# Deeper ring of attention-weight tiles in the two multi-head graph-attention layers, borrowing idle feature buffers

A Trainium2 kernel in raw Bass, reviewed for correctness before it was run.

## The reference

~~~python
import numpy as np
import jax
import jax.numpy as jnp
def _softmax(x, axis=-1):
    return jax.nn.softmax(x, axis=axis)
def _gelu(x):
    return jax.nn.gelu(x, approximate=True)
def _silu(x):
    return jax.nn.silu(x)
def _sigmoid(x):
    return jax.nn.sigmoid(x)
def _layernorm(x, axis=-1, eps=1e-5):
    m = jnp.mean(x, axis=axis, keepdims=True)
    v = jnp.var(x, axis=axis, keepdims=True)
    return (x - m) / jnp.sqrt(v + eps)
def _scatter_add(tgt, idx, src, axis=0):
    return tgt.at[idx].add(src)
def _segment_sum(src, seg, n):
    return jax.ops.segment_sum(src, seg, n)
kernel_name = 'mk_adj_preln_d4_adj_128_148598'
def setup_inputs(seed: int = 0):
    np.random.seed(seed)
    _w = jnp.asarray
    def _rec_inputs():
        import jax
        import jax.numpy as jnp
        _gk = jax.random.key(seed)
        x = -0.000929 + 1 * jax.random.normal(jax.random.fold_in(_gk, 1), (8, 2048, 128), jnp.float32)
        _a = jax.random.bernoulli(jax.random.fold_in(_gk, 2), 0.00390625, (8, 2048, 2048))
        adj = _a.astype(jnp.int32)
        return x, adj
    x, adj = _rec_inputs()
    def _L0_gnn_setup():
        import jax, jax.numpy as jnp
        import numpy as np
        ALPHA = 0.2
        NEG = -9000000000000000.0
        key = jax.random.key(seed)
        ks = jax.random.split(key, 6)
        B, N, F, H, D = (16, 512, 128, 8, 32)
        x = jax.random.normal(ks[0], (B, N, F), dtype=jnp.float32)
        adj = jax.random.randint(ks[1], (B, N, N), 0, 2, dtype=jnp.int32)
        W1 = jax.random.normal(ks[2], (H, F, D), dtype=jnp.float32) * (1.414 * (6.0 / (F + D)) ** 0.5)
        a1 = jax.random.normal(ks[3], (H, 2 * D), dtype=jnp.float32) * 0.2
        W2 = jax.random.normal(ks[4], (H * D, F), dtype=jnp.float32) * (1.414 * (6.0 / (H * D + F)) ** 0.5)
        a2 = jax.random.normal(ks[5], (2 * F,), dtype=jnp.float32) * 0.2
        return {'x': x, 'adj': adj, 'W1': W1, 'a1': a1, 'W2': W2, 'a2': a2}
    _L0_gnn_all = _L0_gnn_setup()
    _L0_gnn_in = {k: v for k, v in _L0_gnn_all.items() if k in ('W1', 'a1', 'W2', 'a2', )}
    del _L0_gnn_all
    def _L1_gnn_setup():
        import jax, jax.numpy as jnp
        import numpy as np
        IN_F = 128
        OUT_F = 128
        EPS = 1e-05
        NEG = -1e+30
        key = jax.random.key(seed)
        ks = jax.random.split(key, 8)
        B, N = (2, 1024)
        h = jax.random.normal(ks[0], (B, N, IN_F), dtype=jnp.float32)
        adj = jax.random.randint(ks[1], (B, N, N), 0, 2, dtype=jnp.int32)
        s = (6.0 / (IN_F + OUT_F)) ** 0.5
        W_self = jax.random.uniform(ks[2], (IN_F, OUT_F), jnp.float32, -s, s)
        W_neigh = jax.random.uniform(ks[3], (IN_F, OUT_F), jnp.float32, -s, s)
        b_self = jnp.zeros((OUT_F,), jnp.float32)
        b_neigh = jnp.zeros((OUT_F,), jnp.float32)
        gamma = jnp.ones((OUT_F,), jnp.float32)
        beta = jnp.zeros((OUT_F,), jnp.float32)
        return {'h': h, 'adj': adj, 'W_self': W_self, 'b_self': b_self, 'W_neigh': W_neigh, 'b_neigh': b_neigh, 'gamma': gamma, 'beta': beta}
    _L1_gnn_all = _L1_gnn_setup()
    _L1_gnn_in = {k: v for k, v in _L1_gnn_all.items() if k in ('W_self', 'b_self', 'W_neigh', 'b_neigh', 'gamma', 'beta', )}
    del _L1_gnn_all
    def _L2_gnn_setup():
        import jax, jax.numpy as jnp
        import numpy as np
        B, N, IN_DIM, OUT_DIM, HEADS = (8, 2048, 128, 128, 4)
        HEAD_DIM = OUT_DIM // HEADS
        NEG_BIG = -9000000000000000.0
        key = jax.random.key(seed)
        k1, k2, k3, k4 = jax.random.split(key, 4)
        h = jax.random.normal(k1, (B, N, IN_DIM), dtype=jnp.float32)
        A = jax.random.randint(k2, (B, N, N), 0, 2, dtype=jnp.int32)
        w_bound = (6.0 / (IN_DIM + OUT_DIM)) ** 0.5
        W = jax.random.uniform(k3, (IN_DIM, OUT_DIM), minval=-w_bound, maxval=w_bound, dtype=jnp.float32)
        a_bound = (6.0 / (2 * HEAD_DIM + 1)) ** 0.5
        a = jax.random.uniform(k4, (2 * HEAD_DIM, 1), minval=-a_bound, maxval=a_bound, dtype=jnp.float32)
        return {'h': h, 'A': A, 'W': W, 'a': a}
    _L2_gnn_all = _L2_gnn_setup()
    _L2_gnn_in = {k: v for k, v in _L2_gnn_all.items() if k in ('W', 'a', )}
    del _L2_gnn_all
    def _L3_gnn_setup():
        import jax, jax.numpy as jnp
        import numpy as np
        BATCH, SEQ, D_IN, D_OUT = (32, 1024, 128, 128)
        NEG_SLOPE = 0.1
        key = jax.random.key(seed)
        k1, k2, k3, k4 = jax.random.split(key, 4)
        nodes = jax.random.normal(k1, (BATCH, SEQ, D_IN), dtype=jnp.float32)
        adjacent = jax.random.randint(k2, (BATCH, SEQ, SEQ), 0, 2, dtype=jnp.int32)
        W = jax.random.normal(k3, (D_IN, D_OUT), dtype=jnp.float32) / np.sqrt(D_IN)
        B = jax.random.normal(k4, (D_IN, D_OUT), dtype=jnp.float32) / np.sqrt(D_IN)
        return {'nodes': nodes, 'adjacent': adjacent, 'W': W, 'B': B}
    _L3_gnn_all = _L3_gnn_setup()
    _L3_gnn_in = {k: v for k, v in _L3_gnn_all.items() if k in ('W', 'B', )}
    del _L3_gnn_all
    return {
        "x": x,
        "adj": adj,
        "L0_gnn_W1": _L0_gnn_in["W1"],
        "L0_gnn_a1": _L0_gnn_in["a1"],
        "L0_gnn_W2": _L0_gnn_in["W2"],
        "L0_gnn_a2": _L0_gnn_in["a2"],
        "L1_gnn_W_self": _L1_gnn_in["W_self"],
        "L1_gnn_b_self": _L1_gnn_in["b_self"],
        "L1_gnn_W_neigh": _L1_gnn_in["W_neigh"],
        "L1_gnn_b_neigh": _L1_gnn_in["b_neigh"],
        "L1_gnn_gamma": _L1_gnn_in["gamma"],
        "L1_gnn_beta": _L1_gnn_in["beta"],
        "L2_gnn_W": _L2_gnn_in["W"],
        "L2_gnn_a": _L2_gnn_in["a"],
        "L3_gnn_W": _L3_gnn_in["W"],
        "L3_gnn_B": _L3_gnn_in["B"],
    }
def reference(x, adj, L0_gnn_W1, L0_gnn_a1, L0_gnn_W2, L0_gnn_a2, L1_gnn_W_self, L1_gnn_b_self, L1_gnn_W_neigh, L1_gnn_b_neigh, L1_gnn_gamma, L1_gnn_beta, L2_gnn_W, L2_gnn_a, L3_gnn_W, L3_gnn_B):
    import jax
    import jax.numpy as jnp
    def _L0_gnn_ref(x, adj, W1, a1, W2, a2):
        import jax, jax.numpy as jnp
        import numpy as np
        ALPHA = 0.2
        NEG = -9000000000000000.0
        mask = adj > 0
        h = jnp.einsum('bnf,hfd->bhnd', x, W1)
        D = h.shape[-1]
        f1 = jnp.einsum('bhnd,hd->bhn', h, a1[:, :D])
        f2 = jnp.einsum('bhnd,hd->bhn', h, a1[:, D:])
        e = jax.nn.leaky_relu(f1[..., :, None] + f2[..., None, :], ALPHA)
        e = jnp.where(mask[:, None, :, :], e, NEG)
        att = jax.nn.softmax(e, axis=-1)
        hp = jnp.einsum('bhij,bhjd->bhid', att, h)
        hp = jax.nn.elu(hp)
        B, H, N, Dh = hp.shape
        xc = hp.transpose(0, 2, 1, 3).reshape(B, N, H * Dh)
        h2 = jnp.einsum('bnk,kc->bnc', xc, W2)
        C = h2.shape[-1]
        g1 = jnp.einsum('bnc,c->bn', h2, a2[:C])
        g2 = jnp.einsum('bnc,c->bn', h2, a2[C:])
        e2 = jax.nn.leaky_relu(g1[:, :, None] + g2[:, None, :], ALPHA)
        e2 = jnp.where(mask, e2, NEG)
        att2 = jax.nn.softmax(e2, axis=-1)
        hp2 = jnp.einsum('bij,bjc->bic', att2, h2)
        return jax.nn.elu(hp2) + x
    def _L1_gnn_ref(h, adj, W_self, b_self, W_neigh, b_neigh, gamma, beta):
        import jax, jax.numpy as jnp
        import numpy as np
        IN_F = 128
        OUT_F = 128
        EPS = 1e-05
        NEG = -1e+30
        dtype = h.dtype
        N = adj.shape[-1]
        eye = jnp.eye(N, dtype=dtype)
        adj_ns = adj.astype(dtype) * (1.0 - eye)
        mask = adj_ns > 0
        cand = jnp.where(mask[..., None], h[:, None, :, :], jnp.asarray(NEG, dtype))
        mx = cand.max(axis=2)
        has_neigh = mask.any(axis=-1, keepdims=True)
        neigh_agg = jnp.where(has_neigh, mx, h)
        self_feat = jnp.einsum('bnf,fo->bno', h, W_self) + b_self
        neigh_feat = jnp.einsum('bnf,fo->bno', neigh_agg, W_neigh) + b_neigh
        out = self_feat + neigh_feat
        mu = out.mean(axis=-1, keepdims=True)
        var = out.var(axis=-1, keepdims=True)
        out = (out - mu) * jax.lax.rsqrt(var + EPS) * gamma + beta
        return jax.nn.relu(out)
    def _L2_gnn_ref(h, A, W, a):
        import jax, jax.numpy as jnp
        import numpy as np
        B, N, IN_DIM, OUT_DIM, HEADS = (8, 2048, 128, 128, 4)
        HEAD_DIM = OUT_DIM // HEADS
        NEG_BIG = -9000000000000000.0
        batch, n, _ = h.shape
        Wh = (h @ W).reshape(batch, n, HEADS, HEAD_DIM).transpose(2, 0, 1, 3)
        Wh1 = Wh @ a[:HEAD_DIM, :]
        Wh2 = Wh @ a[HEAD_DIM:, :]
        e = Wh1 + jnp.swapaxes(Wh2, 2, 3)
        e = jnp.where(e > 0, e, 0.2 * e)
        e = jnp.where(A[None] > 0, e, NEG_BIG)
        attn = jax.nn.softmax(e, axis=-1)
        h_prime = attn @ Wh
        h_prime = h_prime.transpose(1, 2, 0, 3).reshape(batch, n, OUT_DIM)
        return h_prime
    def _L3_gnn_ref(nodes, adjacent, W, B):
        import jax, jax.numpy as jnp
        import numpy as np
        BATCH, SEQ, D_IN, D_OUT = (32, 1024, 128, 128)
        NEG_SLOPE = 0.1
        mask = (adjacent != 0).astype(nodes.dtype)
        counts = mask.sum(axis=1)
        pooled = jnp.einsum('boi,bod->bid', mask, nodes)
        pooled = jnp.where(counts[..., None] > 0, pooled / jnp.maximum(counts, 1.0)[..., None], jnp.zeros((), dtype=nodes.dtype))
        updated = nodes @ B + pooled @ W
        return jax.nn.leaky_relu(updated, negative_slope=NEG_SLOPE)
    h = jnp.maximum(_layernorm(x, axis=-1), 0.0)
    x = x + _L0_gnn_ref(h, adj, L0_gnn_W1, L0_gnn_a1, L0_gnn_W2, L0_gnn_a2)
    h = jnp.maximum(_layernorm(x, axis=-1), 0.0)
    x = x + _L1_gnn_ref(h, adj, L1_gnn_W_self, L1_gnn_b_self, L1_gnn_W_neigh, L1_gnn_b_neigh, L1_gnn_gamma, L1_gnn_beta)
    h = jnp.maximum(_layernorm(x, axis=-1), 0.0)
    x = x + _L2_gnn_ref(h, adj, L2_gnn_W, L2_gnn_a)
    h = jnp.maximum(_layernorm(x, axis=-1), 0.0)
    x = x + _L3_gnn_ref(h, adj, L3_gnn_W, L3_gnn_B)
    return x
_drawn_inputs = setup_inputs
def setup_inputs(seed=0):
    import zlib
    import numpy as np
    out = dict(_drawn_inputs(seed))
    spreads = {'L1_gnn_b_self': (0.0, 0.731),
     'L1_gnn_b_neigh': (0.0, 0.7),
     'L1_gnn_gamma': (1.0, 0.2),
     'L1_gnn_beta': (0.0, 0.378)}
    factors = {'L2_gnn_a': 2.821}
    for name, (base, spread) in spreads.items():
        noise = np.random.default_rng([zlib.crc32(name.encode()), seed]).standard_normal(out[name].shape)
        drawn = base * np.exp(spread * noise) if base else spread * noise
        out[name] = jnp.asarray(drawn.astype(out[name].dtype))
    for name, factor in factors.items():
        out[name] = (out[name] * factor).astype(out[name].dtype)
    return out
~~~

## The kernel before

This version passed the check below.

Parts that the change does not touch are left out, as marked.

~~~python
from contextlib import ExitStack
import concourse.bass as bass
from concourse import mybir
ALU = mybir.AluOpType
ACT = mybir.ActivationFunctionType
AX = mybir.AxisListType.X
F8 = mybir.dt.float8e4
F32, BF16, F16 = mybir.dt.float32, mybir.dt.bfloat16, mybir.dt.float16
U8, U32, I32 = mybir.dt.uint8, mybir.dt.uint32, mybir.dt.int32
P = 128
EPS = 1e-5
SLOPE = 0.2
SLOPE3 = 0.1
GQ, GD = 40.0, 10.0
KEYS = 8
ONE8 = 56
LOADS = 14
class Layer:
    def __init__(self, name, H, D, KB):
        self.name, self.H, self.D, self.KB = name, H, D, KB
        self.C = D + 1
        self.width = max(self.C, 128)
        self.per_bank = 512 // self.width
def build(nc, x, adj, W1, a1, W2, a2, Wself, bself, Wneigh, bneigh, gamma, beta, WC, aC, W3, B3, out):
    B, N, F = x.shape
    T = N // P
    LA = Layer("gat_heads", W1.shape[0], W1.shape[2], 1)
    LB = Layer("gat_out", 1, F, W1.shape[0] * W1.shape[2] // P)
    LC = Layer("gat_mid", 4, WC.shape[1] // 4, 1)
    HIDDEN = LA.H * LA.D
    KW = N + KEYS
    SP3 = 3 * F + 2
    ROUNDS = B * T * N // KEYS
    SHARE = 2 * T // LA.H
    LIST_ALL, LIST_LA, LIST_LC = (0, 4), (0, 2), (LA.H + 1, 3)
    LIST_LB, LIST_L3 = LA.H, T - 1
    END_AT = 3
    assert LIST_LC[0] + LC.H // 2 * LIST_LC[1] == LIST_L3 and LA.H // 2 * LIST_ALL[1] == T
    with ExitStack() as ctx:
        def sb(name, shape, dt=F32):
            return ctx.enter_context(nc.sbuf_tensor(name, shape, dt))
        def sem(name):
            return ctx.enter_context(nc.semaphore(name))
        A = sb("A", [P, T, N], U8)
        AT = sb("AT", [P, T, N], U8)
        X = sb("X", [P, T, F])
# ... lines 47 to 51 left out
        G = sb("G", [P, KEYS, F])
# ... lines 53 to 100 left out
        cumf = sb("cumf", [1, T + 1])
        cum = sb("cum", [1, B * (T + 1)], I32)
        base = sb("base", [1, 1])
        keys8 = sb("keys8", [P, KEYS])
        found_idx = sb("found_idx", [P, KEYS], U32)
        stage_i32 = Rb[:, :, :].bitcast(I32)
        f1row, f2row = Pbuf[0:8, 0, :], Pbuf[0:8, 1, :]
        xc = xcbuf[:, :].rearrange("p (t c) -> p t c", t=T)
        Dg = xcbuf[:, T * F:T * F + T * F // 2].bitcast(BF16).rearrange("p (t c) -> p t c", t=T)
        stage_bf = Pbuf[:, 0, :].bitcast(BF16).rearrange("p (u n) -> p u n", u=2)
        PS3 = WHbuf[:, 0:T * SP3 // 2].bitcast(BF16).rearrange("p (t c) -> p t c", t=T)
        A8 = AT[:, :, :].bitcast(F8)
        Y = xcbuf[:, 0:T * F].rearrange("p (t f) -> p t f", t=T)
        Pflat = Pbuf[:, :, :].rearrange("p u n -> p (u n)")
        rest = Pbuf[:, 0, :].rearrange("p (t f) -> p t f", t=T)
        def WH(L):
            return WHbuf[:, 0:T * L.H * L.C].rearrange("p (t h c) -> p t h c", t=T, h=L.H)
        ps = ctx.enter_context(nc.psum_tensor("ps", [P, 8, 512], F32))
        psb = ps[:, :, :].rearrange("p b c -> p (b c)").bitcast(BF16).rearrange("p (b c) -> p b c", b=4)
        table = nc.dram_tensor("table", [N + 1, F], F32, kind="Internal").ap()
        x1 = nc.dram_tensor("x1", [B, P, T * F], F32, kind="Internal").ap()
        h1 = nc.dram_tensor("h1", [B, P, T * F], F32, kind="Internal").ap()
        bytes_A = nc.dram_tensor("bytes_A", [B * T, P, N], U8, kind="Internal").ap()
        bytes_AT = nc.dram_tensor("bytes_AT", [B * T, P, N], U8, kind="Internal").ap()
        lists = nc.dram_tensor("lists", [ROUNDS + 1, P, KEYS], U32, kind="Internal").ap()
        rrows = nc.dram_tensor("rrows", [3, 8, N], F32, kind="Internal").ap()
        w_in = sem("w_in")
        w_fold = sem("w_fold")
        cchain = sem("cchain")
        consts = sem("consts")
        ready = sem("ready")
        settled = sem("settled")
        zero_in = sem("zero_in")
        x_in = sem("x_in")
        x1_out = sem("x1_out")
        bytes_out = sem("bytes_out")
        x1_in = sem("x1_in")
# ... lines 138 to 149 left out
        S = {L: {k: sem(f"{L.name}_{k}") for k in (
# ... lines 151 to 178 left out
        M = {m: {k: sem(f"{m}_{k}") for k in ("T", "hT", "W", "ev", "y")} for m in ("sage", "pool")}
# ... lines 180 to 186 left out
        LN_CHAIN, PREP_CHAIN, LV_CHAIN, POOL_CHAIN, TREE = 7, 8, 12, 4, 10
        POST = {LA: 7, LB: 9, LC: 5}
        ACC_READ = 2
        MINNED = {LA: 5, LB: 6}
        P0 = {LA: 2 * T, LB: 0, LC: 2 * T}
        def plain(eng):
            eng.wait_ge(ready, 1)
        def settle(eng):
            eng.sem_inc(settled, 1)
        class Chain:
            def __init__(self, eng, s, start, total):
                self.eng, self.s, self.start, self.total, self.n = eng, s, start, total, 0
            def __call__(self, ins):
                self.n += 1
                ins.then_inc(self.s, 1)
                plain(self.eng)
                self.eng.wait_ge(self.s, self.start + self.n)
# ... lines 204 to 223 left out
        def _(sp):
# ... lines 225 to 241 left out
            def of(array, n):
                return array[bass.ds(n, 1)].rearrange("o p c -> (o p) c")
            def tile_of(buffer, t):
                return buffer[:, bass.ds(t, 1), :].rearrange("p o c -> p (o c)")
            def flat(buffer):
                return buffer[:, :, :].rearrange("p t f -> p (t f)")
            def exponentials(L, li, b):
                s = S[L]
# ... lines 250 to 253 left out
                sp.wait_ge(s["rst"], b * 16 + 16)
                settle(sp)
            def head_rows(L, li, b, hh):
                s = S[L]
                for u in range(2):
                    plain(sp)
                    sp.wait_ge(s["p"], (b * L.H + hh * 2 + (u + 1)) * T)
                    src = rrows[li, bass.ds(hh * 2 + u, 1), :].rearrange("o n -> (o n)")
                    sp.dma_start(Rb[:, u, :], src.partition_broadcast(P)).then_inc(s[f"rin{u}"], 16)
            def load(b, alone):
                with sp.Fori(0, T // 2) as tt:
                    for u in range(2):
# ... lines 266 to 268 left out
                        sp.wait_ge(cast_done, b * T + tt * 2 + (u + 1))
                        src = adj[bass.ds(b, 1), bass.ds(tt * (2 * P) + u * P, P), :].rearrange("o p n -> (o p) n")
                        sp.dma_start(stage_i32[:, u, :], src).then_inc(adj_in[u], 16)
            def first(b, alone):
                exponentials(LA, 0, b)
                plain(sp)
                sp.wait_ge(cast_done, b * T + (T + 2))
                sp.wait_ge(at_done, b * T + (T + 2))
                settle(sp)
                with sp.Fori(0, LA.H // 2) as hh:
                    head_rows(LA, 0, b, hh)
                    for k in range(SHARE):
                        sp.dma_start(of(bytes_A, b * T + hh * SHARE + k), tile_of(A, hh * SHARE + k)).then_inc(bytes_out, 16)
                        sp.dma_start(of(bytes_AT, b * T + hh * SHARE + k), tile_of(AT, hh * SHARE + k)).then_inc(bytes_out, 16)
                if not alone:
                    restore(b)
                exponentials(LB, 1, b)
                sp.dma_start(Rb[:, 0, :], rrows[1, 0, :].partition_broadcast(P)).then_inc(S[LB]["rin0"], 16)
                plain(sp)
                sp.wait_ge(ln[1]["h"], b * T + T)
                sp.dma_start(of(h1, b), flat(Hn)).then_inc(x1_out, 16)
                sp.dma_start(of(x1, b), flat(X)).then_inc(x1_out, 16)
                if not alone:
                    plain(sp)
                    sp.wait_ge(maxima, b)
                    settle(sp)
                sp.dma_start(table[1:N + 1, :].rearrange("(t p) f -> p t f", p=P), Hn[:, :, :]).then_inc(tab_in, 16)
                plain(sp)
                sp.wait_ge(tab_in, b * 16 + 16)
                sp.wait_ge(x1_out, b * 32 + 32)
                sp.wait_ge(bytes_out, b * (2 * T * 16) + 2 * T * 16)
                settle(sp)
            def restore(after):
                plain(sp)
                sp.wait_ge(out_done, after * 16)
                settle(sp)
                sp.dma_start(flat(Hn2), of(h1, after - 1)).then_inc(x1_in, 16)
                sp.dma_start(flat(X2), of(x1, after - 1)).then_inc(x1_in, 16)
            def second(b, alone):
                if alone:
                    restore(b + 1)
                with sp.Fori(0, T) as t:
                    sp.dma_start(tile_of(AT, t), of(bytes_AT, b * T + t)).then_inc(AT_in, 16)
                exponentials(LC, 2, b)
                with sp.Fori(0, LC.H // 2) as hh:
                    head_rows(LC, 2, b, hh)
                plain(sp)
                sp.wait_ge(S[LC]["p"], b * (LC.H * T) + LC.H * T + P0[LC])
                settle(sp)
                with sp.Fori(0, T) as t:
                    sp.dma_start(tile_of(AT, t), of(bytes_A, b * T + t)).then_inc(A_in, 16)
            def last_layer(b, following, alone):
                if following is not None:
                    load(following, False)
                plain(sp)
                sp.wait_ge(x_done, b + 1)
                sp.dma_start(out[bass.ds(b, 1)].rearrange("o (t p) f -> p (o t) f", p=P), X2[:, :, :]).then_inc(out_done, 16)
            sp.sem_inc(out_done, 16)
            pipeline(sp, load, first, second, last_layer)
            sp.wait_ge(out_done, B * 16 + 16)
        @block.gpsimd
        def _(pool):
            built = [0]
            def c(ins):
                built[0] += 1
                ins.then_inc(cchain, 1)
                pool.wait_ge(cchain, built[0])
            c(pool.memset(ones[:, :], 1.0))
            c(pool.memset(shiftq[:, :], GQ))
# ... lines 338 to 346 left out
            c(pool.affine_select(out=offdiag[:, :], in_=ones[:, :], compare_op=ALU.not_equal, fill=0.0, base=0,
                                 pattern=[[-1, P]], channel_multiplier=1))
            numbers = Rb[:, 0, :].bitcast(I32)
            c(pool.iota(numbers, [[1, N]], base=1, channel_multiplier=0))
            c(pool.tensor_copy(iota[:, :], numbers))
            c(pool.iota(tmpi[:, :], [[P, T]], base=1, channel_multiplier=1))
            pool.tensor_copy(selfidx[:, :], tmpi[:, :]).then_inc(consts, 1)
            def greater(v, a, b):
                v(pool.tensor_tensor(b, b, a, ALU.subtract))
                settle(pool)
                v(pool.tensor_scalar(b, b, 0.0, None, ALU.max))
                v(pool.tensor_tensor(a, a, b, ALU.add))
            def rows_of(r, slot, dst):
                plain(pool)
                pool.wait_ge(list_in, r * 16 + 32)
                pool.dma_start(idx[:, slot, :], lists[bass.ds(r, 1)].rearrange("o p k -> (o p) k")).then_inc(idx_in, 16)
                plain(pool)
                pool.wait_ge(idx_in, r * 16 + 16)
                settle(pool)
                for k in range(KEYS):
                    pool.indirect_dma_start(
                        out=dst[:, k, :], out_offset=None, in_=table,
                        in_offset=bass.IndirectOffsetOnAxis(ap=idx[:, slot, k:k + 1], axis=0)).then_inc(got[k], 16)
            def gather(b):
                plain(pool)
# ... lines 372 to 401 left out
        def _(act):
# ... lines 403 to 411 left out
            def prepare(L, b):
                s = S[L]
                with act.Fori(0, T // 2) as tt:
# ... lines 415 to 421 left out
                    for u in range(2):
# ... lines 423 to 425 left out
                        for k, row in enumerate((f1row, f2row)):
                            act.activation(row[0:L.H, bass.ds(tt * (2 * P) + u * P, P)],
                                           ps[0:L.H, 4 + u, k * P:(k + 1) * P], ACT.Copy).then_inc(s["row"], 1)
                plain(act)
                act.wait_ge(s["hs"], b + 1)
                act.activation(hsum[:, 0:L.H * L.C], ps[:, 6, 0:L.H * L.C], ACT.Copy).then_inc(s["hsc"], 1)
                plain(act)
                act.wait_ge(s["v"], b * PREP_CHAIN + 7)
# ... lines 434 to 436 left out
            def elu_exp(L, n):
                plain(act)
                act.wait_ge(S[L]["pv"], n * POST[L] + MINNED[L] + 2 * POST[L])
                E = Es if L is LA else xcbuf[:, 0:T * L.D]
                act.activation(E, E, ACT.Exp).then_inc(S[L]["e"], 1)
            def operands(m, b, results, following=None):
                with act.Fori(0, T // 2) as tt:
# ... lines 444 to 452 left out
                    if results:
                        for u in range(2):
                            plain(act)
                            act.wait_ge(M[m]["W"], b * T + tt * 2 + (u + 3))
                            act.activation(Y[:, bass.ds(tt * 2 + u, 1), :],
                                           ps[:, 2 + u, 0:F].rearrange("p (o f) -> p o f", o=1), ACT.Copy).then_inc(M[m]["ev"], 1)
            def store_lists(b, t):
                lo = act.value_load(cum[0:1, bass.ds(b * (T + 1) + t, 1)], min_val=0, max_val=ROUNDS)
# ... lines 461 to 465 left out
            def cast(b, tt):
                for u in range(2):
# ... lines 468 to 473 left out
                    act.activation(A[:, bass.ds(tt * 2 + u, 1), :], stage_i32[:, u, :].rearrange("p (o n) -> p o n", o=1),
                                   ACT.Copy, scale=float(ONE8)).then_inc(cast_done, 1)
            def load(b, alone):
                with act.Fori(0, T // 2) as tt:
                    cast(b, tt)
            def first(b, alone):
                norm(0, b, X, Hn, ACT.Relu)
                prepare(LA, b)
# ... lines 482 to 494 left out
                norm(1, b, X, Hn, ACT.Relu)
            def second(b, alone):
                operands("sage", b, False)
                norm(4, b, Y, Y, ACT.Identity)
                norm(2, b, X2, Hn2, ACT.Relu)
                prepare(LC, b)
                if not alone:
                    start, count = LIST_LC
                    with act.Fori(0, LC.H // 2) as hh:
                        for k in range(count):
                            store_lists(b + 1, hh * count + (start + k))
            def last_layer(b, following, alone):
                norm(3, b, X2, Hn2, ACT.Relu)
                plain(act)
                act.wait_ge(ln[3]["h"], b * T + T)
                act.activation(PS3[:, :, 0:F], Hn2[:, :, :], ACT.Copy).then_inc(part, 1)
                for k in (1, 2):
                    plain(act)
# ... lines 513 to 530 left out
        def _(dve):
# ... lines 532 to 550 left out
            def prepare(L, b):
                s, wh = S[L], WH(L)
                settle(dve)
                with dve.Fori(0, T // 2) as tt:
                    for u in range(2):
# ... lines 556 to 558 left out
                        dve.tensor_copy(wh[:, bass.ds(tt * 2 + u, 1), :, 0:L.D].rearrange("p o h d -> p (o h) d"),
                                        ps[:, 2 + u, 0:L.H * L.D].rearrange("p (h d) -> p h d", h=L.H)).then_inc(s["ev"], 1)
                        dve.tensor_copy(f2c[:, bass.ds(tt * 2 + u, 1), 0:L.H].rearrange("p o h -> p (o h)"),
                                        ps[:, 2 + u, L.H * L.D:L.H * L.D + L.H]).then_inc(s["ev"], 1)
                v = Chain(dve, s["v"], b * PREP_CHAIN, PREP_CHAIN)
                plain(dve)
# ... lines 565 to 575 left out
                v(dve.tensor_tensor(f2c[:, :, 0:L.H], f2c[:, :, 0:L.H],
                                    ps[:, 7, 0:L.H].rearrange("p (o h) -> p o h", o=1).broadcast_to([P, T, L.H]), ALU.subtract))
                plain(dve)
                dve.wait_ge(s["exp"], b * 3 + 2)
                v(dve.tensor_tensor(wh, wh, d[:, :, 0:L.H].rearrange("p t (h o) -> p t h o", o=1).broadcast_to([P, T, L.H, L.C]),
                                    ALU.mult))
                v.end()
            def weigh(L, slot, loaded, h, hn, between=()):
                after = dict(between)
                s = S[L]
                plain(dve)
                dve.wait_ge(s[f"rin{slot}"], loaded)
                for jb in range(T):
                    plain(dve)
                    dve.wait_ge(s["pe"], hn * T + (jb + 1))
                    dve.scalar_tensor_tensor(Pbuf[:, jb % 2, :], Rb[:, slot, :], q[:, jb, h], AT[:, jb, :],
                                             ALU.max, ALU.mult).then_inc(s["p"], 1)
                    if jb in after:
                        after[jb]()
            def finish(L, slot, h, hn, lone):
                s, C = S[L], L.C
                v = Chain(dve, s["pv"], (hn + 2) * POST[L], POST[L])
                Z = Pflat[:, 0:T * C] if L is LB else Zs[:, 0:T * C]
                E = (xcbuf[:, 0:T * L.D] if L is LB else Es).rearrange("p (t c) -> p t c", c=L.D)
                zt = Z.rearrange("p (t c) -> p t c", c=C)
                o = zt[:, :, 0:L.D]
                hs = hsum[:, 0:C] if L is LB else hsum[:, bass.ds(h * C, C)]
                plain(dve)
                dve.wait_ge(s["pe"], (hn + 1) * T + 2)
                v(dve.tensor_tensor(zt, lone[:, :].rearrange("p (t o) -> p t o", o=1).broadcast_to([P, T, C]),
                                    hs.rearrange("p (o c) -> p o c", o=1).broadcast_to([P, T, C]), ALU.mult))
                if L is LB:
                    full, w = T // L.per_bank, L.per_bank * C
                    zf = Z[:, 0:full * w].rearrange("p (b c) -> p b c", b=full)
                    v(dve.tensor_tensor(zf, zf, ps[:, 0:full, 0:w], ALU.add))
                    v(dve.tensor_tensor(Z[:, full * w:], Z[:, full * w:], ps[:, full, 0:T * C - full * w], ALU.add))
                else:
                    acc = ps[:, 4 * slot:4 * slot + 4, :].rearrange("p b (t c) -> p (b t) c", c=L.width)[:, :, 0:C]
                    v(dve.tensor_tensor(zt, zt, acc, ALU.add))
                v(dve.reciprocal(rden[:, :], zt[:, :, L.D]))
                v(dve.tensor_tensor(o, o, rden[:, :].rearrange("p (t o) -> p t o", o=1).broadcast_to([P, T, L.D]), ALU.mult))
                if L is LC:
                    xs = X2[:, :, h * L.D:(h + 1) * L.D] if isinstance(h, int) else X2[:, :, bass.ds(h * L.D, L.D)]
                    v(dve.tensor_tensor(xs, xs, o, ALU.add))
                else:
                    v(dve.tensor_scalar(E, o, 0.0, None, ALU.min))
                    plain(dve)
                    dve.wait_ge(s["e"], hn + 1)
                    v(dve.scalar_tensor_tensor(E, o, 0.0, E, ALU.max, ALU.add))
                    if L is LA:
                        v(dve.tensor_scalar(xc[:, :, bass.ds(h * L.D, L.D)], E, -1.0, None, ALU.add))
                    else:
                        v(dve.scalar_tensor_tensor(Hn[:, :, :], E, -1.0, Hn[:, :, :], ALU.add, ALU.add))
                        v(dve.tensor_tensor(X[:, :, :], X[:, :, :], Hn[:, :, :], ALU.add))
                v.end()
            def heads(L, b, lone, lists=None):
                def head(h, pair, u, ended):
                    beside = []
                    if ended is not None:
                        beside.append((END_AT, lambda: finish(L, 1 - u, ended, b * L.H + ended, lone)))
                    if lists:
                        graph, start, count = lists
                        share = range(count // 2) if u == 0 else range(count // 2, count)
                        beside += list_tiles(graph, [pair * count + (start + k) for k in share], END_AT + 1)
                    weigh(L, u, (b * (L.H // 2) + pair + 1) * 16, slice(h, h + 1) if isinstance(h, int) else bass.ds(h, 1), b * L.H + h, beside)
                head(0, 0, 0, None)
                settle(dve)
# ... lines 643 to 686 left out
            folded = [0]
            def f(ins):
                folded[0] += 1
                ins.then_inc(w_fold, 1)
                dve.wait_ge(w_fold, folded[0])
            prod = Hn[:, :, :].rearrange("p t f -> p (t f)")
# ... lines 693 to 719 left out
            def take(b, tt):
                for u in range(2):
                    n = b * T + tt * 2 + u
                    plain(dve)
                    dve.wait_ge(at_ps, n + 3)
                    dve.tensor_scalar(AT[:, :, bass.ds(tt * (2 * P) + u * P, P)],
                                      psb[:, 3, :].rearrange("p (j i) -> p j i", j=T), float(ONE8), None,
                                      ALU.mult).then_inc(at_done, 1)
                    plain(dve)
                    dve.wait_ge(cast_done, n + 3)
                    dve.scalar_tensor_tensor(Dg[:, bass.ds(tt * 2 + u, 1), :].rearrange("p o c -> p (o c)"),
                                             A[:, bass.ds(tt * 2 + u, 1), bass.ds(tt * (2 * P) + u * P, P)].rearrange("p o c -> p (o c)"),
                                             0.0, identb[:, :], ALU.is_gt, ALU.mult).then_inc(dg_done, 1)
            def load(b, alone):
                with dve.Fori(0, T // 2) as tt:
                    take(b, tt)
            def first(b, alone):
# ... lines 737 to 745 left out
                dve.wait_ge(deg_ps, b + 1)
                v(dve.tensor_reduce(mdeg[:, 0:1], ps[0:T, 4, 0:P], AX, ALU.max))
                v(dve.tensor_scalar(mdegi[:, 0:1], mdeg[:, 0:1], float(KEYS - 1), None, ALU.add))
                v(dve.tensor_scalar(mdegi[:, 1:2], mdegi[:, 0:1], 3, None, ALU.arith_shift_right))
                v(dve.tensor_scalar(mdeg[:, 1:2], mdegi[:, 1:2], 2.0, None, ALU.max))
                plain(dve)
                dve.wait_ge(cum_ps, b + 1)
                v(dve.tensor_scalar(cumf[:, :], ps[0:1, 5, 0:T + 1], base[:, 0:1], None, ALU.add))
                v(dve.tensor_copy(cum[:, bass.ds(b * (T + 1), T + 1)], cumf[:, :]))
                v(dve.tensor_copy(base[:, :], cumf[:, T:T + 1]))
                v.end()
                plain(dve)
                dve.wait_ge(x_in, (b + 1) * T * 16)
                statistics(0, b, X)
                prepare(LA, b)
                heads(LA, b, lone, (b, *(LIST_ALL if alone else LIST_LA)))
                prepare(LB, b)
                weigh(LB, 0, (b + 1) * 16, slice(0, 1), b, () if alone else list_tiles(b, [LIST_LB], 1))
                finish(LB, 0, 0, b, lone)
                statistics(1, b, X)
            def second(b, alone):
                with dve.Fori(0, T // 2) as tt:
                    for u in range(2):
                        plain(dve)
                        dve.wait_ge(M["sage"]["W"], b * T + tt * 2 + (u + 3))
                        dve.tensor_tensor(Y[:, bass.ds(tt * 2 + u, 1), :].rearrange("p o f -> p (o f)"), ps[:, 2 + u, 0:F],
                                          rowsb[:, 0, :], ALU.add).then_inc(M["sage"]["ev"], 1)
                plain(dve)
                dve.wait_ge(M["sage"]["ev"], (b + 1) * T + 2)
                statistics(4, b, Y)
                v = Chain(dve, M["sage"]["y"], b * 3, 3)
                plain(dve)
                dve.wait_ge(x1_in, (b + 1) * 32)
                dve.wait_ge(ln[4]["h"], (b + 1) * T)
                for op, row in ((ALU.mult, 2), (ALU.add, 3)):
                    v(dve.tensor_tensor(Y, Y,
                                        rowsb[:, row:row + 1, :].broadcast_to([P, T, F]), op))
                v(dve.scalar_tensor_tensor(X2[:, :, :], Y, 0.0, X2[:, :, :], ALU.max, ALU.add))
                v.end()
                statistics(2, b, X2)
                prepare(LC, b)
                plain(dve)
                dve.wait_ge(AT_in, (b + 1) * (T * 16))
                if alone:
                    heads(LC, b, lone)
                else:
                    heads(LC, b, lone_before, (b + 1, *LIST_LC))
            def last_layer(b, following, alone):
                statistics(3, b, X2)
                dve.memset(PS3[:, :, 3 * F:SP3], 1.0).then_inc(ones3, 1)
                plain(dve)
                dve.wait_ge(part, b * 3 + 1)
                dve.tensor_tensor(rest, Hn2[:, :, :], PS3[:, :, 0:F], ALU.subtract).then_inc(rest_done, 1)
                plain(dve)
                dve.wait_ge(part, b * 3 + 2)
                dve.tensor_tensor(rest, rest, PS3[:, :, F:2 * F], ALU.subtract).then_inc(rest_done, 1)
                if not alone:
                    for work in list_tile(b + 1, LIST_L3):
                        work()
                with dve.Fori(0, T // 2) as tt:
                    for u in range(2):
# ... lines 807 to 809 left out
                        v = Chain(dve, pool_v, (n + 2) * POOL_CHAIN, POOL_CHAIN)
                        v(dve.tensor_scalar(count[:, u, :], ps[:, 4 + u, 3 * F:3 * F + 1], 1.0, None, ALU.max))
                        v(dve.reciprocal(count[:, u, :], count[:, u, :]))
                        v(dve.tensor_reduce(pooled[:, u, :], ps[:, 4 + u, 0:3 * F].rearrange("p (k f) -> p f k", k=3), AX, ALU.add))
                        v(dve.tensor_scalar(pooled[:, u, :], pooled[:, u, :], count[:, u, :], None, ALU.mult))
                        v.end()
                    if following is not None:
                        take(following, tt)
                v = Chain(dve, M["pool"]["y"], b, 1)
                plain(dve)
                dve.wait_ge(M["pool"]["ev"], (b + 1) * T + 2)
                v(dve.scalar_tensor_tensor(Y, Y, SLOPE3, Y, ALU.mult, ALU.max))
                dve.tensor_tensor(X2[:, :, :], X2[:, :, :], Y, ALU.add).then_inc(x_done, 1)
            pipeline(dve, load, first, second, last_layer)
        @block.tensor
        def _(pe):
            def prepare(L, b, source, arrived):
                s, w = S[L], Wf[L]
                W = L.H * L.D + L.H
# ... lines 829 to 831 left out
                for tt in range(T // 2):
                    for u in range(2):
# ... lines 834 to 838 left out
                        for k in range(L.KB):
                            ins = pe.transpose(ps[:, u, k * P:(k + 1) * P],
                                               source[:, tt * 2 + u, k * P:(k + 1) * P],
                                               ident[:, :])
                        ins.then_inc(s["T"], 1)
                    for u in range(2):
                        n = b * T + tt * 2 + u
# ... lines 846 to 849 left out
                        for k in range(L.KB):
                            pe.matmul(ps[:, 2 + u, 0:W], hT[:, u, k, :], w["cat"][:, k, :], start=k == 0, stop=k == L.KB - 1)
                        for e, wf in enumerate((w["f1"], w["f2"])):
                            for k in range(L.KB):
                                ins = pe.matmul(ps[0:L.H, 4 + u, e * P:(e + 1) * P], wf[:, k, :], hT[:, u, k, :],
                                                start=k == 0, stop=k == L.KB - 1)
                        ins.then_inc(s["W"], 1)
                plain(pe)
                pe.wait_ge(s["v"], b * PREP_CHAIN + 2)
                pe.matmul(ps[:, 6, 0:L.H * L.C], ones[:, :], hpart[:, 0:L.H * L.C], start=True, stop=True).then_inc(s["hs"], 1)
                plain(pe)
                pe.wait_ge(s["v"], b * PREP_CHAIN + 4)
                pe.matmul(ps[:, 7, 0:L.H], ones[0:L.H, :], cdiag[0:L.H, 0:L.H], start=True, stop=True).then_inc(s["cb"], 1)
            def sums(L, bank, h, hn):
                s = S[L]
                if L is not LB:
                    plain(pe)
                    pe.wait_ge(s["pv"], hn * POST[L] + ACC_READ)
                for jb in range(T):
                    plain(pe)
                    pe.wait_ge(s["p"], hn * T + (jb + 1 + P0[L]))
                    rhs = WHbuf[:, bass.ds(h * L.C + jb * L.H * L.C, L.width)]
                    for i in range(T):
                        c0 = i % L.per_bank * L.width
                        ins = pe.matmul(ps[:, bank + i // L.per_bank, c0:c0 + L.width], Pbuf[:, jb % 2, i * P:(i + 1) * P], rhs,
                                        start=(jb == 0 and i % L.per_bank == 0), stop=(jb == T - 1), skip_group_check=True)
                    ins.then_inc(s["pe"], 1)
            def heads(L, b):
                plain(pe)
                pe.wait_ge(S[L]["v"], (b + 1) * PREP_CHAIN)
                settle(pe)
                with pe.Fori(0, L.H // 2) as hh:
                    for u in range(2):
                        sums(L, 4 * u, hh * 2 + u, b * L.H + hh * 2 + u)
            def square(m, b, weights, following=None):
                s = M[m]
                for tt in range(T // 2):
                    if m == "pool":
                        for u in range(2):
                            n = b * T + tt * 2 + u
                            plain(pe)
                            pe.wait_ge(pool_v, n * POOL_CHAIN + POOL_CHAIN)
                            settle(pe)
                            for k in range(T):
                                ins = pe.matmul(ps[:, 4 + u, 0:3 * F + 1],
                                                A8[:, k, (tt * 2 + u) * P:(tt * 2 + u + 1) * P],
                                                PS3[:, k, 0:3 * F + 1], start=k == 0, stop=k == T - 1)
                            ins.then_inc(pool_ps, 1)
                    for u in range(2):
                        n = b * T + tt * 2 + u
                        plain(pe)
                        pe.wait_ge(s["hT"], n + 1)
                        if m == "pool":
                            pe.wait_ge(pool_v, (n + 3) * POOL_CHAIN)
                        pe.transpose(ps[:, u, 0:P], Hn2[:, tt * 2 + u, :], ident[:, :])
                        sec = pooled[:, u, :] if m == "pool" else Agg[:, tt * 2 + u, :]
                        pe.transpose(ps[:, u, P:2 * P], sec, ident[:, :]).then_inc(s["T"], 1)
                    for u in range(2):
                        n = b * T + tt * 2 + u
                        plain(pe)
                        pe.wait_ge(s["hT"], n + 3)
                        pe.wait_ge(s["ev"], n + 1)
                        for k in range(2):
                            ins = pe.matmul(ps[:, 2 + u, 0:F], hT[:, u, k, :], weights[:, k, :], start=k == 0, stop=k == 1)
                        ins.then_inc(s["W"], 1)
                    if following is not None:
                        transposed(following, tt)
            pe.sem_inc(at_ps, 2)
            for L in (LA, LB, LC):
                pe.sem_inc(S[L]["W"], 2)
                pe.sem_inc(S[L]["pe"], 2)
            for m in ("sage", "pool"):
                pe.sem_inc(M[m]["W"], 2)
            pe.wait_ge(ready, 1)
            def transposed(b, tt):
                for u in range(2):
                    n = b * T + tt * 2 + u
                    plain(pe)
                    pe.wait_ge(bf_done, n + 1)
                    pe.wait_ge(at_done, n + 2)
                    for jb in range(T):
                        ins = pe.transpose(psb[:, 3, jb * P:(jb + 1) * P], stage_bf[:, u, jb * P:(jb + 1) * P], identb[:, :])
                    ins.then_inc(at_ps, 1)
            def load(b, alone):
                with pe.Fori(0, T // 2) as tt:
                    transposed(b, tt)
            def first(b, alone):
                pe.transpose(ps[0:T, 4, 0:P], deg[:, :], ident[:, :]).then_inc(deg_ps, 1)
                plain(pe)
                pe.wait_ge(lv, b * LV_CHAIN + 9)
                settle(pe)
                pe.matmul(ps[0:1, 5, 0:T + 1], mdeg[:, 1:2], before[:, :], start=True, stop=True).then_inc(cum_ps, 1)
                prepare(LA, b, Hn, ln[0]["h"])
                heads(LA, b)
                prepare(LB, b, xc, None)
                plain(pe)
                pe.wait_ge(S[LB]["v"], (b + 1) * PREP_CHAIN)
                sums(LB, 0, 0, b)
            def second(b, alone):
                plain(pe)
                pe.wait_ge(maxima, b + 1)
                pe.wait_ge(S[LB]["pv"], (b + (2 if alone else 3)) * POST[LB] + 3)
                pe.wait_ge(x1_in, (b + 1) * 32)
                square("sage", b, Wsn)
                prepare(LC, b, Hn2, ln[2]["h"])
                heads(LC, b)
            def last_layer(b, following, alone):
                plain(pe)
                pe.wait_ge(part, (b + 1) * 3)
# ... lines 959 to 962 left out
_INS = ["x", "adj", "L0_gnn_W1", "L0_gnn_a1", "L0_gnn_W2", "L0_gnn_a2", "L1_gnn_W_self", "L1_gnn_b_self", "L1_gnn_W_neigh",
        "L1_gnn_b_neigh", "L1_gnn_gamma", "L1_gnn_beta", "L2_gnn_W", "L2_gnn_a", "L3_gnn_W", "L3_gnn_B"]
def kernel(**inputs):
# ... lines 966 to 970 left out
    for name in _INS:
        a = np.ascontiguousarray(inputs[name])
        arrays["in_" + name] = a
        args.append(nc.dram_tensor("in_" + name, a.shape, mybir.dt.from_np(a.dtype), kind="ExternalInput").ap())
    out = nc.dram_tensor("out", inputs["x"].shape, F32, kind="ExternalOutput").ap()
# ... lines 976 to 979 left out
~~~

## The change

The change lets VectorE run four weight tiles ahead of TensorE in the two multi-head attention layers, where it could run only two ahead before. The two extra tiles need no new SBUF: `LA` borrows `Hn2` and `X2`, `LC` borrows `Hn2` and `X`, and `LB` keeps the two halves of `Pbuf`. The initial credit of each `pe` semaphore becomes the ring's length. New waits hold back the restore of the previous batch, the load of the next batch and the first borrowed writes until each lent buffer is idle.

~~~diff
--- before.py
+++ after.py
@@ -112,8 +112,11 @@
         A8 = AT[:, :, :].bitcast(F8)
         Y = xcbuf[:, 0:T * F].rearrange("p (t f) -> p t f", t=T)
         Pflat = Pbuf[:, :, :].rearrange("p u n -> p (u n)")
         rest = Pbuf[:, 0, :].rearrange("p (t f) -> p t f", t=T)
+        tiles_P = {L: [Pbuf[:, 0, :], Pbuf[:, 1, :]] + [buffer[:, :, :].rearrange("p t f -> p (t f)") for buffer in spare]
+                   for L, spare in ((LA, (Hn2, X2)), (LB, ()), (LC, (Hn2, X)))}
+        free_P = {L: len(tiles_P[L]) for L in tiles_P}
         def WH(L):
             return WHbuf[:, 0:T * L.H * L.C].rearrange("p (t h c) -> p t h c", t=T, h=L.H)
         ps = ctx.enter_context(nc.psum_tensor("ps", [P, 8, 512], F32))
         psb = ps[:, :, :].rearrange("p b c -> p (b c)").bitcast(BF16).rearrange("p (b c) -> p b c", b=4)
@@ -280,9 +283,9 @@
                     for k in range(SHARE):
                         sp.dma_start(of(bytes_A, b * T + hh * SHARE + k), tile_of(A, hh * SHARE + k)).then_inc(bytes_out, 16)
                         sp.dma_start(of(bytes_AT, b * T + hh * SHARE + k), tile_of(AT, hh * SHARE + k)).then_inc(bytes_out, 16)
                 if not alone:
-                    restore(b)
+                    restore(b, b)
                 exponentials(LB, 1, b)
                 sp.dma_start(Rb[:, 0, :], rrows[1, 0, :].partition_broadcast(P)).then_inc(S[LB]["rin0"], 16)
                 plain(sp)
                 sp.wait_ge(ln[1]["h"], b * T + T)
@@ -297,17 +300,18 @@
                 sp.wait_ge(tab_in, b * 16 + 16)
                 sp.wait_ge(x1_out, b * 32 + 32)
                 sp.wait_ge(bytes_out, b * (2 * T * 16) + 2 * T * 16)
                 settle(sp)
-            def restore(after):
+            def restore(after, latest):
                 plain(sp)
                 sp.wait_ge(out_done, after * 16)
+                sp.wait_ge(S[LA]["pe"], latest * (LA.H * T) + LA.H * T + free_P[LA])
                 settle(sp)
                 sp.dma_start(flat(Hn2), of(h1, after - 1)).then_inc(x1_in, 16)
                 sp.dma_start(flat(X2), of(x1, after - 1)).then_inc(x1_in, 16)
             def second(b, alone):
                 if alone:
-                    restore(b + 1)
+                    restore(b + 1, b)
                 with sp.Fori(0, T) as t:
                     sp.dma_start(tile_of(AT, t), of(bytes_AT, b * T + t)).then_inc(AT_in, 16)
                 exponentials(LC, 2, b)
                 with sp.Fori(0, LC.H // 2) as hh:
@@ -318,8 +322,11 @@
                 with sp.Fori(0, T) as t:
                     sp.dma_start(tile_of(AT, t), of(bytes_A, b * T + t)).then_inc(A_in, 16)
             def last_layer(b, following, alone):
                 if following is not None:
+                    plain(sp)
+                    sp.wait_ge(S[LC]["pe"], b * (LC.H * T) + LC.H * T + free_P[LC])
+                    settle(sp)
                     load(following, False)
                 plain(sp)
                 sp.wait_ge(x_done, b + 1)
                 sp.dma_start(out[bass.ds(b, 1)].rearrange("o (t p) f -> p (o t) f", p=P), X2[:, :, :]).then_inc(out_done, 16)
@@ -587,9 +594,9 @@
                 dve.wait_ge(s[f"rin{slot}"], loaded)
                 for jb in range(T):
                     plain(dve)
                     dve.wait_ge(s["pe"], hn * T + (jb + 1))
-                    dve.scalar_tensor_tensor(Pbuf[:, jb % 2, :], Rb[:, slot, :], q[:, jb, h], AT[:, jb, :],
+                    dve.scalar_tensor_tensor(tiles_P[L][jb % free_P[L]], Rb[:, slot, :], q[:, jb, h], AT[:, jb, :],
                                              ALU.max, ALU.mult).then_inc(s["p"], 1)
                     if jb in after:
                         after[jb]()
             def finish(L, slot, h, hn, lone):
@@ -600,9 +607,9 @@
                 zt = Z.rearrange("p (t c) -> p t c", c=C)
                 o = zt[:, :, 0:L.D]
                 hs = hsum[:, 0:C] if L is LB else hsum[:, bass.ds(h * C, C)]
                 plain(dve)
-                dve.wait_ge(s["pe"], (hn + 1) * T + 2)
+                dve.wait_ge(s["pe"], (hn + 1) * T + free_P[L])
                 v(dve.tensor_tensor(zt, lone[:, :].rearrange("p (t o) -> p t o", o=1).broadcast_to([P, T, C]),
                                     hs.rearrange("p (o c) -> p o c", o=1).broadcast_to([P, T, C]), ALU.mult))
                 if L is LB:
                     full, w = T // L.per_bank, L.per_bank * C
@@ -757,8 +764,11 @@
                 plain(dve)
                 dve.wait_ge(x_in, (b + 1) * T * 16)
                 statistics(0, b, X)
                 prepare(LA, b)
+                if not (alone or (isinstance(b, int) and b == 1)):
+                    plain(dve)
+                    dve.wait_ge(out_done, b * 16)
                 heads(LA, b, lone, (b, *(LIST_ALL if alone else LIST_LA)))
                 prepare(LB, b)
                 weigh(LB, 0, (b + 1) * 16, slice(0, 1), b, () if alone else list_tiles(b, [LIST_LB], 1))
                 finish(LB, 0, 0, b, lone)
@@ -785,8 +795,10 @@
                 statistics(2, b, X2)
                 prepare(LC, b)
                 plain(dve)
                 dve.wait_ge(AT_in, (b + 1) * (T * 16))
+                plain(dve)
+                dve.wait_ge(x1_out, (b + (1 if alone else 2)) * 32)
                 if alone:
                     heads(LC, b, lone)
                 else:
                     heads(LC, b, lone_before, (b + 1, *LIST_LC))
@@ -870,9 +882,9 @@
                     pe.wait_ge(s["p"], hn * T + (jb + 1 + P0[L]))
                     rhs = WHbuf[:, bass.ds(h * L.C + jb * L.H * L.C, L.width)]
                     for i in range(T):
                         c0 = i % L.per_bank * L.width
-                        ins = pe.matmul(ps[:, bank + i // L.per_bank, c0:c0 + L.width], Pbuf[:, jb % 2, i * P:(i + 1) * P], rhs,
+                        ins = pe.matmul(ps[:, bank + i // L.per_bank, c0:c0 + L.width], tiles_P[L][jb % free_P[L]][:, i * P:(i + 1) * P], rhs,
                                         start=(jb == 0 and i % L.per_bank == 0), stop=(jb == T - 1), skip_group_check=True)
                     ins.then_inc(s["pe"], 1)
             def heads(L, b):
                 plain(pe)
@@ -916,9 +928,9 @@
                         transposed(following, tt)
             pe.sem_inc(at_ps, 2)
             for L in (LA, LB, LC):
                 pe.sem_inc(S[L]["W"], 2)
-                pe.sem_inc(S[L]["pe"], 2)
+                pe.sem_inc(S[L]["pe"], free_P[L])
             for m in ("sage", "pool"):
                 pe.sem_inc(M[m]["W"], 2)
             pe.wait_ge(ready, 1)
             def transposed(b, tt):
~~~

## The check

The check is the build for the chip, then a run in the instruction-level simulator with its race detector on. The run must end, and the outputs must be finite and agree with the reference within bounds. The ways it can end:

A. it passes
B. a data race: two accesses to the same memory (SBUF, PSUM or DRAM) that nothing orders, a PSUM bank conflict among them
C. a semaphore race: a wait that different increments can meet, or an increment or clear that is not ordered with a wait and can change what the wait sees
D. deadlock or hang: instructions wait on each other for ever, whether the build finds the cycle, the simulator stops, or the run times out
E. NaN or inf turns up in an output or on the way
F. wrong values: finite, but they differ from the reference by more than the check allows
G. a read of memory that was never written or still holds another tile's data, or an access out of bounds
H. the build refuses the kernel: no space, an operand or instruction that the hardware rules do not allow, or a check of the builder such as low-precision accumulation
I. the chip stops the program with an error

## The review, before the run

**Ring credit.** TensorE seeds `pe.sem_inc(S[L]["pe"], free_P[L])`, which is 4, 2 and 4 for `LA`, `LB` and `LC`. Block g = hn·16 + jb waits for `hn * T + (jb + 1)`. With credit 4 that means g − 3 blocks have completed, so block g − 4, the last user of that tile, is done. T = 16 is a multiple of both 4 and 2, so `jb % free_P[L]` stays continuous across heads and batches. Writer and reader use the same `tiles_P[L][jb % free_P[L]]`. RAW is ordered by `p`, whose numbering is unchanged.

**finish.** It waits for `(hn + 1) * T + free_P[L]`, exactly all blocks of that head. Its interleaved call follows jb = 3 of the next head. That block already needed pe ≥ (hn+1)·16 + 4, the same value, so no new cycle appears. The accumulator banks remain guarded by `pv` and `ACC_READ`.

**LA borrowing Hn2 and X2.** The visible code gives the order first(b), second(b−1), last_layer(b−1). The previous owner is therefore last_layer(b−2), ending with the `out` store of `X2`.
- `out_done` starts at 16 and has 16·b after the store of batch b−2. The new VectorE wait `b * 16` is exact.
- That store follows `x_done`, which follows the pool matmuls, the transposes of `Hn2` and ScalarE's reads.
- At b = 1 there is no earlier store. The only earlier tile users are batch 0's `LA` blocks, covered by `pe`, so skipping the wait is safe.

**restore.** It overwrites `Hn2` and `X2` by DMA. It now waits for `latest * (LA.H * T) + LA.H * T + free_P[LA]`. For b = 1 that is 128 + 128 + 4 = 260, the full count after two batches. The call in `second` when alone uses latest = b, also the full count.

SP has issued every `head_rows` of `LA` before this wait, and LA's remaining work needs nothing later from SP. Readers in `second` still wait for `x1_in`. No deadlock.

**LC borrowing Hn2.** The `sage` and `LC` transposes read it first. VectorE's `LC` preparation consumes the projections, which follow the transposes. Afterwards `norm(3, ...)` rewrites `Hn2` only after `statistics(3, ...)`, itself after the last `finish` saw TensorE done.

**LC borrowing X.** `X` was last read by the store to `x1`. The wait `(b + (1 if alone else 2)) * 32` counts two 16-increment stores per batch through batch b+1, or through b when alone. Both values are exact. The next batch's load waits for `b * (LC.H * T) + LC.H * T + free_P[LC]`, all of LC's reads. `LC.finish` updates `X2`, which is rightly absent from LC's ring.

**Shapes and dtypes.** `Hn2`, `X2` and `X` flatten to 16·128 = 2048 = N columns of fp32, like `Pbuf[:, 0, :]`. Every operand starts at partition 0. No SBUF is added and the arithmetic order is unchanged.

**Other aliases.** `f1row`, `stage_bf`, `rest` and `Pflat` live in `Pbuf`. `Y`, `Dg` and `xc` live in `xcbuf`. None touches a borrowed buffer. `LB` keeps depth 2 and its `Z` in `Pflat`.

**Least trust.** The `X` loan deserves it, because the load of `x` is in omitted lines. `x_in` counts T DMAs per batch, which fits the body of `load`, and the new wait stands before `load(following, False)`. An omitted wait on `pe` that still assumes credit 2 would also be loose. Every visible user has been updated. List-building scratch cannot be one of these buffers, since lists are built in phases where each already held live data.

Chances: A 85%, B 7%, C 2%, D 3%, E 0.5%, F 1%, G 0.5%, H 1%, I 0%.

Forecast: A

## The result

The version passed the check.

## Which parts matter

Each of these was run through the same check:

- the change without its part at lines 591 to 604 (from `dve.scalar_tensor_tensor(Pbuf[:, jb % 2, :], Rb[:, slot, :], q[:, jb, `) of the kernel before: failed with a data race ("RaceCondition: Single-core race (core 0) / WRITE(Pbuf) without proper synchronization with prior op WRITE(Pbuf) which is DVE instruction #134, but this WRITE is only synchronized with DVE instructions through #133. / Prior Instruction I-4126 : DVE TensorScalarPtr wait:S[gat_heads_pe]>=1 out=[dt.float32@Pbuf_set:[[4096, 128], [1, 2048]]] in=[dt.float32@Rb_set:[[4096, 128], [1, 2048]], dt.float32@q_set:[[128, 128], [1, 1]], dt.uint8@AT_set:[[32768, 128], [1, 2048]]] op0=AluOpType.max reverse0=False op1=AluOpType.mult reverse1=False apply_transpose=False is")
- the change without its part at lines 761 to 789 (from `heads(LA, b, lone, (b, *(LIST_ALL if alone else LIST_LA)))`) of the kernel before: passed the check
- the change without its part at lines 874 to 920 (from `ins = pe.matmul(ps[:, bank + i // L.per_bank, c0:c0 + L.width], Pbuf[:`) of the kernel before: produced NaN or inf ("NonfiniteError: rden has 1440 nonfinite elements, 2.197265625%")

## Why

**Ring depth and credit agree.** In `weigh`, VectorE writes `tiles_P[L][jb % free_P[L]]` once `pe` reaches `hn * T + (jb + 1)`. In `sums`, TensorE reads the same tile after `p`. TensorE first posts `pe.sem_inc(S[L]["pe"], free_P[L])`. With a credit of 4, block g needs g − 3 finished blocks, so block g − 4, the tile's last user, is done. T = 16 is a multiple of 4 and of 2, so the rotation carries on from head to head.

**Credit 4 over two tiles.** The run without the part at lines 591 to 604 shows this slip. VectorE wrote `Pbuf[:, jb % 2, :]` while the credit stayed 4; that part also holds `finish`, whose wait went back to `(hn + 1) * T + 2`. Block jb = 2 then waits for `pe` ≥ 3, which the credit alone meets, and it overwrites the half that block 0 wrote. The message names as the prior write an instruction waiting on `S[gat_heads_pe]>=1`. The wait's formula gives 1 only at hn = 0, jb = 0. The message does not identify the later write's trip; jb = 2 is the first to reuse that half.

**Reader and writer must name the same tile.** The run without the part at lines 874 to 920 left VectorE on four tiles and TensorE on `Pbuf[:, jb % 2, ...]` with credit 2. Block 4 waits for `pe` ≥ 5, that is three finished blocks, so it cannot overwrite `Pbuf` half 0 before block 2 has read it. This fits a report that names no race.

Blocks 2 and 3 of every four then multiplied weights of the blocks two before. Only 8 of the 16 weight tiles reached the sums. A row whose neighbours all lie in the other eight tiles gets a zero denominator, and `dve.reciprocal(rden[:, :], zt[:, :, L.D])` gives inf.

At edge probability 1/256 over 1024 columns, about e^-4, or 1.8 %, of rows are hit. The tool reported 2.197 %, which is 45 of 2048 entries. Its count of 1440 is 45 × 32, which fits the read of `rden` broadcast to `[P, T, L.D]` with D = 32; the message itself does not say so. That version's `finish` still asked for `(hn + 1) * T + free_P[L]`, two more than credit 2 can supply after the last head. A hang there was possible but never reached.

**The new VectorE waits.** The run without the part at lines 761 to 789 passed, so neither wait is needed for this check.
- For `X`, the visible code explains it. SP waits on `x1_out` in `first` for the same count, before it issues the `AT` loads in `second`. VectorE already waits on `AT_in`, so it already follows the stores.
- For `X2`, no visible wait on `out_done` besides the new one makes VectorE follow the `out` store before `LA` borrows it. SP's own `out_done` wait is in `restore`, after it issues `LA`'s head rows. Lines left out, or the way the check orders DMAs, may cover it. The evidence does not settle which.

**Lent buffers handed back.** `restore` waits for `latest * (LA.H * T) + LA.H * T + free_P[LA]`. For latest = 1 that is 128 + 128 + 4 = 260, every `LA` block of two batches plus the credit. A constant left at 2 would let the DMA into `Hn2` and `X2` start with two blocks unfinished. The load of the next batch has the matching wait for `LC`. These SP waits left out: not run.

**LC's use of Hn2.** The transposes in `square` and `prepare` read `Hn2` before `LC`'s weights are built, and `norm(3, ...)` rewrites it only after `LC`'s last `finish`. Part of that chain is in lines left out.

## On a chip

The Trainium skill's page "DMA: Bandwidth & Descriptors" says completion is not FIFO per issuing engine, so on a chip the semaphore of a later SP transfer that runs on fewer engines does not show that the `out` store has finished reading `X2`. Within one engine's queue the page does say that when a later descriptor completes, an earlier one has finished reading, so a later transfer over the same engines may give the order; the engine counts are not shown. The `out_done` wait on VectorE therefore looks worth keeping although the check passed without it; no run on a chip is shown. Nothing shown says whether the deeper ring is faster.

## The review in hindsight

The forecast was right. The step that decided it was the count under "Ring credit": block g waits until block g − 4 is done, the tile index is the same on both engines, and `finish` asks for the full count. The two failing runs broke exactly that agreement.

There is one gap, not an error. The review rightly called the waits on `out_done` and `x1_out` "exact" and rested the loans of `X2` and `X` on them, without asking whether an earlier wait already gave the order. Without both, the version still passed. For `X` the code shows why: `sp.wait_ge(x1_out, b * 32 + 32)` in `first` precedes the `AT` loads whose `AT_in` VectorE already awaited.

The remark that list scratch "cannot be one of these buffers" was inference about lines left out, though nothing contradicted it.

## What to carry to other kernels

When a ring of tiles grows, change together the writer's index, the reader's index, the initial credit and every wait that has the old credit as a constant. The runs show that credit 4 over two tiles is a race on the write. They also show that a reader left on the old index, with the old credit, can fail with no race reported and give NaN or inf instead. When a buffer is lent, find the wait that already follows its last user before crediting a new one: a run that passes without a wait shows only that this check did not need it.
